# A change to a kernel

A Trainium2 kernel in raw Bass. Each change is traced through the code before it is run; then its result is given, and at the end why.

## The inputs

From the reference program:

~~~python
kernel_name = 'mk_adj_resnorm_d4_adj_r2_d1d8d0'
~~~

The reference program's inputs, by name, type and shape:

~~~text
x: float32 [16, 512, 64]
adj: float32 [512, 512]
L0_gnn_intervention_value: float32 [1, 64]
L0_gnn_W1: float32 [64, 128]
L0_gnn_b1: float32 [64]
L0_gnn_W2: float32 [64, 64]
L0_gnn_b2: float32 [64]
L1_gnn_Wh: float32 [8, 64, 128]
L1_gnn_bh: float32 [8, 128]
L1_gnn_W_out: float32 [1024, 64]
L1_gnn_b_out: float32 [64]
L2_gnn_W: float32 [64, 64]
L3_gnn_weight: float32 [64, 64]
L3_gnn_a: float32 [128, 1]
L3_gnn_bias: float32 [64]
~~~

## The kernel

This version passes the check below. Parts that the changes do not touch are left out, as marked.

~~~python
from contextlib import ExitStack
import concourse.bass as bass
from concourse import mybir
ALU = mybir.AluOpType
ACT = mybir.ActivationFunctionType
AX = mybir.AxisListType
F32 = mybir.dt.float32
F32R = mybir.dt.float32r
I32 = mybir.dt.int32
P = 128
B = 16
N = 512
D = 64
T = N // P
HEADS = 8
HID = 128
LN_EPS = 1e-5
CHUNKS = 4
SLOTS = 4
LAG = 3
LOWEST = -3.0e38
def value_wait(engine, semaphore, value):
    if not (isinstance(value, int) and value <= 0):
        engine.wait_ge(semaphore, value)
def exists(index, total):
    return 0 <= index < total if isinstance(index, int) else True
def gnn_stack_program(nc, x, adj, iv, W1, b1, W2, b2, Wh, bh, Wo, bo, W_l2, W_l3, a_l3, bias_l3, out):
    with ExitStack() as ctx:
        def sb(name, shape, dt=F32):
            return ctx.enter_context(nc.sbuf_tensor(name, shape, dt))
        def sem(name):
            return ctx.enter_context(nc.semaphore(name))
        X = sb("X", [P, T, B * D])
        G = sb("G", [P, B * T * D])
        V = G[:, :].rearrange("p (t c) -> p t c", t=T)
        XT = sb("XT", [P, B * N], F32R)
        A = sb("A", [P, T, N])
# ... lines 38 to 43 left out
        b2_col = sb("b2_col", [P, 1])
        wm_hi = [sb(f"wm_hi{s}", [P, 4, HID], F32R) for s in range(2)]
        wm_lo = [sb(f"wm_lo{s}", [P, 4, HID], F32R) for s in range(2)]
        bb_pair = sb("bb_pair", [P, 2, HID])
# ... lines 48 to 56 left out
        v_st_all = sb("v_st_all", [P, SLOTS, T, 2 * D])
        v_st = [v_st_all[:, s, :, :] for s in range(SLOTS)]
        wm_raw = v_st_all[:, :, :, :].rearrange("p h k o -> p h (k o)")
        v_hi_all = sb("v_hi_all", [P, SLOTS, T, 2 * D], F32R)
        v_lo_all = sb("v_lo_all", [P, SLOTS, T, 2 * D], F32R)
        v_hi = [v_hi_all[:, s, :, :] for s in range(SLOTS)]
        v_lo = [v_lo_all[:, s, :, :] for s in range(SLOTS)]
        GR = T * B
        mean = sb("mean", [P, GR])
        vare = sb("vare", [P, GR])
        root = sb("root", [P, GR])
        rstd = sb("rstd", [P, GR])
        newt = sb("newt", [P, GR])
        newt2 = sb("newt2", [P, GR])
        deg = sb("deg", [P, T])
        dinv = sb("dinv", [P, T])
        x_st_all = sb("x_st_all", [P, 4, T, 2 * D], F32R)
        x_st = [x_st_all[:, s, :, :].rearrange("p t (c d) -> p t c d", c=2) for s in range(4)]
        g_st = sb("g_st", [P, T, D])
        hf = sb("hf", [P, 2, N])
        hr = sb("hr", [P, 2, N], F32R)
        hl = sb("hl", [P, 2, N], F32R)
        hb = sb("hb", [P, 2, T, D])
        hb_hi = x_st_all
        hb_lo = sb("hb_lo", [P, 4, T, HID], F32R)
        xs = sb("xs", [P, N], F32R)
        sc = sb("sc", [P, 4, N])
        ex = sb("ex", [P, 4, N])
        pr = sb("pr", [P, 4, N])
        pT = sb("pT", [P, 2, T, N])
        pT_hi = v_hi_all[:, :, :, :].rearrange("p s t c -> p (s t c)").rearrange("p (u m n) -> p u m n", u=2, m=T)
        pT_lo = v_lo_all[:, :, :, :].rearrange("p s t c -> p (s t c)").rearrange("p (u m n) -> p u m n", u=2, m=T)
        pT_flat = pT[:, :, :, :].rearrange("p u m n -> p (u m n)")
        pT_left = pT_flat[:, 0:T * N].rearrange("p (u m n) -> p u m n", u=2, m=T)
        hb_heads = pT_flat[:, T * N:2 * T * N].rearrange("p (s t c) -> p s t c", s=4, t=T)
        AT = pT[:, 0, :, :]
        w_dup = ex[0:D, 0, :].rearrange("p (j c k) -> p j c k", j=4, c=2)
        whT = sc[:, 0:2, :]
        t1, lr = ex[:, 0:2, :], ex[:, 2:4, :]
        es = sb("es", [P, 2, T, 2])
        vT_sb = [ex[:, s, :] for s in range(SLOTS)]
        eT_sb = [sc[:, s, :] for s in range(SLOTS)]
        hT_sb = [pr[:, s, :] for s in range(SLOTS)]
        rel = sb("rel", [P, N])
        share = sb("share", [P, T, D])
        z = sb("z", [P, N])
        mx = sb("mx", [P, 4])
        ng = sb("ng", [P, 4])
        cc = sb("cc", [P, 4])
        ls = sb("ls", [P, 2, T])
        rc = sb("rc", [P, 2, T])
        y = sb("y", [P, T, D])
        y2 = share
        banks = [ctx.enter_context(nc.psum_tensor(f"bank{i}", [P, N], F32)) for i in range(8)]
        s_x = sem("s_x")
        s_v = sem("s_v")
        s_iv = sem("s_iv")
        s_adj = sem("s_adj")
        s_w0 = sem("s_w0")
        s_wts = sem("s_wts")
        s_ones = sem("s_ones")
        s_wdup_pe = sem("s_wdup_pe")
        s_bd0 = sem("s_bd0")
        s_bd = sem("s_bd")
        s_idp = sem("s_idp")
# ... lines 122 to 164 left out
        CB = B // CHUNKS
        STEPS = 3
        GROUPS0 = 1 + 4 * STEPS
        class AttentionPhase:
            def __init__(self, kind, units, k):
                self.kind, self.units, self.tiles, self.k = kind, units, units * T, k
                self.h_pe = sem(f"{kind}_h_pe")
                self.hf = sem(f"{kind}_hf")
                self.hb = sem(f"{kind}_hb")
                self.mx = sem(f"{kind}_mx")
                self.neg = sem(f"{kind}_neg")
                self.E = sem(f"{kind}_E")
                self.T = sem(f"{kind}_T")
                self.PT = sem(f"{kind}_PT")
                self.rec = sem(f"{kind}_rec")
                self.AV = sem(f"{kind}_AV")
                self.z = sem(f"{kind}_z")
                if kind == "outer":
                    self.stage = sem(f"{kind}_stage")
                if kind != "last":
                    self.hr = sem(f"{kind}_hr")
                    self.hl = sem(f"{kind}_hl")
                    self.S = sem(f"{kind}_S")
                    self.cc = sem(f"{kind}_cc")
                    self.P = sem(f"{kind}_P")
                if kind != "outer":
                    self.hn_pe = sem(f"{kind}_hn_pe")
                if kind != "heads":
                    self.y = sem(f"{kind}_y")
                if kind == "heads":
                    self.xs = sem(f"{kind}_xs")
                    self.wm_hi = sem(f"{kind}_wm_hi")
                    self.wm = sem(f"{kind}_wm")
                    self.rel = sem(f"{kind}_rel")
                    self.hb_hi = sem(f"{kind}_hb_hi")
                    self.hb_lo = sem(f"{kind}_hb_lo")
                    self.PT_lo = sem(f"{kind}_PT_lo")
                    self.share = sem(f"{kind}_share")
                    self.G_pe = sem(f"{kind}_G_pe")
                    self.G = sem(f"{kind}_G")
                if kind == "last":
                    self.es_pe = sem(f"{kind}_es_pe")
                    self.es = sem(f"{kind}_es")
                    self.t1 = sem(f"{kind}_t1")
                    self.lr = sem(f"{kind}_lr")
        heads = AttentionPhase("heads", B * HEADS, HID)
        outer = AttentionPhase("outer", B, D)
        last = AttentionPhase("last", B, D)
        def iterations(engine, units, body):
            pairs = units // 2
            for i in (-1, 0, 1):
                body(i, i % 2)
            with engine.Fori(1, pairs // 2 - 1) as r:
                for p in (0, 1):
                    body(2 * r + p, p)
            for i in range(pairs - 2, pairs + 2):
                body(i, i % 2)
        def squares(c):
            return G[:, c * T * CB * D:(c + 1) * T * CB * D].rearrange("p (t c) -> p t c", t=T)
        def x_chunk(c):
            return X[:, :, c * CB * D:(c + 1) * CB * D]
        def wm_raw_pair(i):
            return wm_raw[:, :, :].rearrange("p h k -> p (h k)")[:, bass.ds(i // B * (4 * HID), 4 * HID)]
        def batch_of(ph, i, unit_in_pair):
            carry, u = divmod(unit_in_pair, 2)
            return (i + carry) % B if ph.kind == "heads" else 2 * (i + carry) + u
        block = ctx.enter_context(nc.Block())
        @block.sync
        def _(sp):
# ... lines 234 to 239 left out
            sp.dma_start(V[0:1, 0, :].rearrange("a (b d) -> a b d", b=B),
                         iv.unsqueeze(1).to_broadcast([1, B, D])).then_inc(s_iv, 16)
            sp.dma_start(bo_bc[:, :], bo.partition_broadcast(P)).then_inc(s_wts, 16)
            sp.dma_start(bias3_bc[:, :], bias_l3.partition_broadcast(P)).then_inc(s_wts, 16)
# ... lines 244 to 252 left out
            def load_biases(i):
                if exists(i, pairs):
                    value_wait(sp, heads.hb, 2 * i)
                    sp.dma_start(bb_pair[:, :, :], bh[bass.ds(i // B * 2, 2), :].rearrange("(a u) o -> a (u o)", a=1)
                                 .to_broadcast([P, 2 * HID])).then_inc(s_bb, 16)
            def load_projection(i, u):
                if exists(i, pairs):
                    value_wait(sp, heads.G_pe, 2 * i + u - 1)
                    sp.dma_start(wo_slot[u][:, :], Wo[bass.ds((i // B * 2 + u) * HID, HID), :])\
                      .then_inc(s_wo[u], 16)
            def head_weights(i):
                load_projection(i - 2, 0)
                load_biases(i)
                load_projection(i - 2, 1)
# ... lines 267 to 279 left out
        def _(pool):
            def after_wait():
                pool.nop(nofuse=True)
# ... lines 283 to 288 left out
            for i in range(B // 2 // SLOTS):
                for s in range(SLOTS):
# ... lines 291 to 295 left out
                    pool.tensor_tensor(v_lo[s][:, :, :], vs, v_hi[s][:, :, :].bitcast(F32),
                                       ALU.subtract).then_inc(s_l0_stage[s], 1)
            pool.wait_ge(s_wts, 16 * N_WTS)
            pool.tensor_copy(W3_hi[:, :, :], W3_sb[:, :, :]).then_inc(s_w3, 1)
            pool.wait_ge(s_w3, 1)
            pool.tensor_tensor(W3_lo[:, :, :], W3_sb[:, :, :], W3_hi[:, :, :].bitcast(F32),
                               ALU.subtract).then_inc(s_w3, 1)
            def attention(ph):
                def body(i, p):
                    for k in range(8):
                        u, t = k // T, k % T
                        q, n = 2 * i + u, 8 * i + k
                        other = (u + 1) % 2
                        if exists(n, ph.tiles):
                            value_wait(pool, ph.mx, n + 1)
                            value_wait(pool, ph.E if ph.kind == "last" else ph.P, n - 3)
                            after_wait()
                            slot = slice(k % 4, k % 4 + 1)
                            pool.tensor_scalar(ng[:, slot], mx[:, slot], -1.0, None, ALU.mult).then_inc(ph.neg, 1)
                            if ph.kind != "last":
                                pool.tensor_scalar(cc[:, slot], mx[:, slot], 0.0, None, ALU.is_equal)\
                                    .then_inc(ph.cc, 1)
                        if t == 0 and ph.kind == "heads" and exists(q - 4, ph.units):
                            value_wait(pool, ph.share, q - 3)
                            after_wait()
                            gs = G[:, bass.ds(batch_of(ph, i, u - 4) * T * D, T * D)]
                            pool.tensor_tensor(gs, gs, share[:, :, :].rearrange("p t d -> p (t d)"), ALU.add)\
                                .then_inc(ph.G, 1)
                        if t == 1 and ph.kind == "heads" and exists(q, ph.units):
                            value_wait(pool, ph.hb_hi, q + 1)
                            after_wait()
                            pool.tensor_tensor(hb_lo[:, 2 * p:2 * p + 2, 2 * u:2 * u + 2, :],
                                               hb_heads[:, 2 * p:2 * p + 2, 2 * u:2 * u + 2, :],
                                               hb_hi[:, 2 * p:2 * p + 2, 2 * u:2 * u + 2, :].bitcast(F32),
                                               ALU.subtract).then_inc(ph.hb_lo, 1)
                        if t == 2 and ph.kind != "last" and exists(q + 1, ph.units):
                            value_wait(pool, ph.hr, q + 2)
                            after_wait()
                            pool.tensor_tensor(hl[0:ph.k, other, :], hf[0:ph.k, other, :],
                                               hr[0:ph.k, other, :].bitcast(F32), ALU.subtract).then_inc(ph.hl, 1)
                        if t == 2 and ph.kind == "outer" and exists(q + 2, ph.units):
                            value_wait(pool, ph.h_pe, q + 2)
                            after_wait()
                            pool.tensor_copy(g_st[:, :, :], G[:, bass.ds(batch_of(ph, i, u + 2) * T * D, T * D)]
                                             .rearrange("p (t d) -> p t d", t=T)).then_inc(ph.stage, 1)
                        if t == 3 and u == 0 and ph.kind == "heads" and exists(i + 1, ph.units // 2):
                            value_wait(pool, ph.wm_hi, i + 2)
                            after_wait()
                            pool.tensor_tensor(wm_lo[1 - p][:, :, :].rearrange("p k o -> p (k o)"),
                                               wm_raw_pair(i + 1),
                                               wm_hi[1 - p][:, :, :].rearrange("p k o -> p (k o)").bitcast(F32),
                                               ALU.subtract).then_inc(ph.wm, 1)
                if ph.kind == "outer":
                    pool.wait_ge(heads.G, heads.units)
                iterations(pool, ph.units, body)
            def low_half_x(j):
                def body(i):
                    for s in range(4):
                        value_wait(pool, s_xt_hi[j], 4 * i + s + 1)
                        after_wait()
                        pool.tensor_tensor(x_st[s][:, :, 1, :], X[:, :, bass.ds((4 * i + s) * D, D)],
                                           x_st[s][:, :, 0, :].bitcast(F32), ALU.subtract).then_inc(s_xt_st[j], 1)
                body(0)
                if j == 0:
# ... lines 360 to 364 left out
                    for t in range(T):
                        pool.wait_ge(s_at2_hi, t + 1)
                        pool.tensor_tensor(AT_lo[:, t, :], AT[:, t, :], AT_hi[:, t, :].bitcast(F32),
                                           ALU.subtract).then_inc(s_at2_lo, 1)
                with pool.Fori(1, B // 4) as i:
                    body(i)
            low_half_x(0)
            attention(heads)
            attention(outer)
            for i in range(B // 2 // SLOTS):
                for s in range(SLOTS):
                    pool.wait_ge(s_l2_hi[s], i + 1)
                    pool.tensor_tensor(v_lo[s][:, :, :], v_st[s][:, :, :], v_hi[s][:, :, :].bitcast(F32),
                                       ALU.subtract).then_inc(s_l2_stage[s], 1)
            pool.wait_ge(s_deg, 1)
            for t in range(T):
# ... lines 381 to 385 left out
        def _(act):
# ... lines 387 to 390 left out
            for j, w in enumerate((W1[:, 0:D], W1[:, D:2 * D], W2, W_l2)):
                act.dma_start(w_dup[:, j, :, :], w.unsqueeze(1).to_broadcast([D, 2, D])).then_inc(s_w0, 16)
            for c in range(2):
                act.dma_start(b1_col[c * D:(c + 1) * D, :], b1.rearrange("(p a) -> p a", a=1)).then_inc(s_w0, 16)
                act.dma_start(b2_col[c * D:(c + 1) * D, :], b2.rearrange("(p a) -> p a", a=1)).then_inc(s_w0, 16)
            for mt in range(T):
                act.wait_ge(s_at_pe, mt + 1)
                nc.scalar.copy(AT[:, mt, :], banks[mt][:, :]).then_inc(s_at, 1)
                nc.scalar.copy(AT_hi[:, mt, :], banks[mt][:, :]).then_inc(s_at_hi, 1)
            for h in range(2):
                act.wait_ge(s_whT_pe, h + 1)
                nc.scalar.copy(whT[:, h, :], banks[5 + h][:, :]).then_inc(s_whT, 1)
            act.wait_ge(s_iv, 16)
            for s in range(SLOTS):
                act.copy(v_hi[s][:, :, :], V[:, :, s * 2 * D:(s + 1) * 2 * D]).then_inc(s_l0_sthi[s], 1)
            def square(j, c):
                act.wait_ge(s_centered, j * CHUNKS + c + 1)
                act.activation(squares(c), x_chunk(c), ACT.Square).then_inc(s_squared, 1)
            def take_root(j, c):
                act.wait_ge(s_var, j * CHUNKS + c + 1)
                act.activation(root[:, c * T * CB:(c + 1) * T * CB], vare[:, c * T * CB:(c + 1) * T * CB],
                               ACT.Sqrt).then_inc(s_root, 1)
            def evacuate_x(j, b):
                act.wait_ge(s_xt_pe[j], b + 1)
                act.copy(XT[:, b * N:(b + 1) * N], banks[b % 4][:, :]).then_inc(s_xt[j], 1)
            def high_half_x(j, c):
                act.wait_ge(s_normed, 2 * j * CHUNKS + c + 1)
                for b in range(c * CB, (c + 1) * CB):
                    if b >= 4:
                        evacuate_x(j, b - 4)
                    act.copy(x_st[b % 4][:, :, 0, :], X[:, :, b * D:(b + 1) * D]).then_inc(s_xt_hi[j], 1)
            for i in range(B // 2 // SLOTS):
                for g in range(GROUPS0 - 1):
                    step = (g - 1) % 4
                    for s in range(SLOTS):
# ... lines 426 to 430 left out
                        if g == 0:
                            act.copy(vT_sb[s], bank[:, :]).then_inc(s_l0_ev[s], 1)
                        elif step == 0:
                            act.copy(eT_sb[s], bank[:, :]).then_inc(s_l0_ev[s], 1)
                        elif step == 1:
                            act.activation(hT_sb[s], bank[:, :], ACT.Relu, bias=b1_col[:, 0:1])\
                               .then_inc(s_l0_ev[s], 1)
                        elif step == 2:
                            act.activation(vT_sb[s], bank[:, :], ACT.Identity, bias=b2_col[:, 0:1])\
                               .then_inc(s_l0_ev[s], 1)
                        else:
                            act.copy(v_hi[s][:, :, :], bank[:, :].rearrange("p (t c) -> p t c", t=T))\
                               .then_inc(s_l0_hi[s], 1)
                    if i == 0 and g == 1:
                        act.wait_ge(s_deg, 1)
                        act.activation(root[:, 0:T], deg[:, :], ACT.Sqrt).then_inc(s_deg, 1)
                    if i == B // 2 // SLOTS - 1:
                        if g == 3:
                            for t in range(SLOTS):
                                act.wait_ge(s_l0_pe[t], GROUPS0 * i + 2)
                        if g in (3, 4):
                            square(0, g - 3)
                        if g in (5, 6):
                            take_root(0, g - 5)
                        if g == 9:
                            high_half_x(0, 0)
            for t in range(T):
                act.wait_ge(s_at2, t + 1)
                act.copy(AT_hi[:, t, :], AT[:, t, :]).then_inc(s_at2_hi, 1)
            def attention(ph):
                kd = ph.k
                def next_features(q, other):
                    value_wait(act, ph.h_pe, q + 2)
                    act.copy(hf[0:kd, other, :], banks[4][0:kd, :]).then_inc(ph.hf, 1)
                    if ph.kind != "last":
                        act.copy(hr[0:kd, other, :], banks[4][0:kd, :]).then_inc(ph.hr, 1)
                def body(i, p):
                    for k in range(8):
                        u, t = k // T, k % T
                        q, n = 2 * i + u, 8 * i + k
                        other = (u + 1) % 2
                        if t == 3 and ph.kind == "heads" and exists(q - 2, ph.units):
                            value_wait(act, ph.AV, q - 1)
                            value_wait(act, ph.z, q - 2)
                            act.activation(rel[:, :], banks[6 + u][:, :], ACT.Relu, scale=0.99).then_inc(ph.rel, 1)
                        if ph.kind == "last" and exists(n, ph.tiles):
                            value_wait(act, ph.es, q + 1)
                            value_wait(act, ph.lr, n - 1)
                            act.activation(t1[:, k % 2, :], banks[u][:, :], ACT.Identity,
                                           bias=es[:, u, t, 0:1]).then_inc(ph.t1, 1)
                        if t == {"heads": None, "outer": 2, "last": 1}[ph.kind] and exists(q + 1, ph.units):
                            next_features(q, other)
                        if exists(n - LAG, ph.tiles):
                            kp = (k - LAG) % 8
                            value_wait(act, ph.T, n - LAG + 1)
                            value_wait(act, ph.AV, (q if t >= LAG else q - 1) - 1)
                            tiles = banks[2 + kp % 2][:, :].rearrange("p (m c) -> p m c", m=T)
                            if ph.kind == "heads" and kp % T >= 2:
                                act.copy(pT_hi[:, kp // T, :, (kp % T - 2) * P:(kp % T - 1) * P], tiles)\
                                   .then_inc(ph.PT, 1)
                            else:
                                whole = pT_left if ph.kind == "heads" else pT
                                act.copy(whole[:, kp // T, :, (kp % T) * P:(kp % T + 1) * P], tiles)\
                                   .then_inc(ph.PT, 1)
                        if t == 2 and ph.kind == "heads" and exists(q + 1, ph.units):
                            next_features(q, other)
                        if t == 1 and ph.kind == "heads" and exists(q, ph.units):
                            value_wait(act, ph.hb, q + 1)
                            act.copy(hb_hi[:, 2 * p:2 * p + 2, 2 * u:2 * u + 2, :],
                                     hb_heads[:, 2 * p:2 * p + 2, 2 * u:2 * u + 2, :]).then_inc(ph.hb_hi, 1)
                        if t == 0 and u == 1 and ph.kind == "heads" and exists(i + 1, ph.units // 2):
                            value_wait(act, ph.hn_pe, 2 * i + 2)
                            act.copy(xs[:, :], XT[:, bass.ds((i + 1) % B * N, N)]).then_inc(ph.xs, 1)
                        if t == 3 and u == 0 and ph.kind == "heads" and exists(i + 1, ph.units // 2):
                            value_wait(act, ph.hn_pe, 2 * i)
                            act.copy(wm_hi[1 - p][:, :, :].rearrange("p k o -> p (k o)"), wm_raw_pair(i + 1))\
                               .then_inc(ph.wm_hi, 1)
                        if ph.kind == "last":
                            if exists(n - 1, ph.tiles):
                                kp = (k - 1) % 8
                                value_wait(act, ph.neg, n)
                                value_wait(act, ph.T, n - 4)
                                value_wait(act, ph.rec, (q if t >= 1 else q - 1) - 1)
                                act.activation(pr[:, kp % 4, :], sc[:, kp % 4, :], ACT.Exp,
                                               bias=ng[:, kp % 4:kp % 4 + 1],
                                               accum_out=ls[:, kp // T, kp % T:kp % T + 1]).then_inc(ph.E, 1)
                        elif exists(n, ph.tiles):
                            value_wait(act, ph.neg, n + 1)
                            value_wait(act, ph.P, n - 3)
                            act.activation(ex[:, k % 4, :], sc[:, k % 4, :], ACT.Exp,
                                           bias=ng[:, k % 4:k % 4 + 1]).then_inc(ph.E, 1)
                iterations(act, ph.units, body)
            def layernorm(j):
                for k in range(CHUNKS + 2):
                    if k < CHUNKS:
                        square(j, k)
                    if 1 <= k <= CHUNKS:
                        take_root(j, k - 1)
                    if j == 1 and k in (2, 3):
                        for s in range((k - 2) * CB // 2, (k - 1) * CB // 2):
                            high_half_values(0, s)
            def high_half_values(i, s):
                act.wait_ge(s_l2_x[s], i + 1)
                act.copy(v_hi[s][:, :, :], v_st[s][:, :, :]).then_inc(s_l2_hi[s], 1)
            def evacuate_product(i, s):
                act.wait_ge(s_l2_pe[s], 2 * i + 1)
                act.copy(eT_sb[s], banks[2 * s][:, :]).then_inc(s_l2_ev[s], 1)
            square(0, 2)
            square(0, 3)
            high_half_x(0, 1)
# ... lines 541 to 546 left out
            attention(heads)
            attention(outer)
            layernorm(1)
            for i in range(B // 2 // SLOTS):
# ... lines 551 to 569 left out
        def _(pe):
            def transpose(to, of, parts=P):
                return pe.transpose(to, of, ident[0:parts, 0:parts])
# ... lines 573 to 599 left out
            def split_product(bank, s):
                for m in range(T):
                    pe.matmul(bank[:, :], v_hi[s][:, m, :], AT_hi[:, m, :], start=(m == 0), stop=False)
                    pe.matmul(bank[:, :], v_hi[s][:, m, :], AT_lo[:, m, :], start=False, stop=False)
                    mm = pe.matmul(bank[:, :], v_lo[s][:, m, :], AT_hi[:, m, :], start=False, stop=(m == T - 1))
                return mm
            pe.wait_ge(s_iv, 16)
            for i in range(B // 2 // SLOTS):
                for g in range(GROUPS0):
                    step = (g - 1) % 4
                    for s in range(SLOTS):
# ... lines 611 to 620 left out
                        elif step == 1:
                            pe.matmul(bank[:, :], w_bd[:, 0, :], vT_sb[s], start=True, stop=False)
                            mm = pe.matmul(bank[:, :], w_bd[:, 1, :], eT_sb[s], start=False, stop=True)
                        elif step == 2:
                            mm = pe.matmul(bank[:, :], w_bd[:, 2, :], hT_sb[s], start=True, stop=True)
                        else:
                            for t in range(T):
                                mm = transpose(bank[:, t * P:(t + 1) * P], vT_sb[s][:, t * P:(t + 1) * P])
# ... lines 629 to 631 left out
            def transposed_x(j):
                def body(i):
                    for s in range(4):
                        value_wait(pe, s_xt_st[j], 4 * i + s + 1)
                        value_wait(pe, s_xt[j], 4 * i + s - 3)
                        pe.nop(nofuse=True)
                        for t in range(T):
                            mm = transpose(banks[s][:, t * P:(t + 1) * P],
                                           x_st[s][:, t, :, :].rearrange("p c d -> p (c d)").bitcast(F32))
                        mm.then_inc(s_xt_pe[j], 1)
                body(0)
                with pe.Fori(1, B // 4) as i:
                    body(i)
                pe.wait_ge(s_xt[j], B)
            def attention(ph):
                kd = ph.k
                def hidden(i, u, q, hi, lo):
                    xt = XT[:, bass.ds(batch_of(ph, i, u + 1) * N, N)]
                    pe.matmul(banks[4][:, :], hi, xt, start=True, stop=False)
                    pe.matmul(banks[4][:, :], lo, xt, start=False, stop=True).then_inc(ph.h_pe, 1)
                def body(i, p):
                    for k in range(8):
                        u, t = k // T, k % T
                        q, n = 2 * i + u, 8 * i + k
                        other = (u + 1) % 2
                        if ph.kind != "last" and exists(n, ph.tiles):
                            value_wait(pe, ph.hr, q + 1)
                            value_wait(pe, ph.hl, q + 1)
                            value_wait(pe, ph.mx, n - 1)
                            high, low = hr[0:kd, u, t * P:(t + 1) * P], hl[0:kd, u, t * P:(t + 1) * P]
                            if ph.kind == "heads":
                                xt = XT[:, bass.ds(batch_of(ph, i, u) * N, N)]
                                pe.matmul(banks[k % 2][:, :], high, xt, start=True, stop=False)
                                pe.matmul(banks[k % 2][:, :], low, xt, start=False, stop=True).then_inc(ph.S, 1)
                            else:
                                pe.matmul(banks[k % 2][:, :], high, hr[0:kd, u, :], start=True, stop=False)
                                pe.matmul(banks[k % 2][:, :], high, hl[0:kd, u, :], start=False, stop=False)
                                pe.matmul(banks[k % 2][:, :], low, hr[0:kd, u, :], start=False, stop=True)\
                                  .then_inc(ph.S, 1)
                        if t == 2 and ph.kind == "last" and exists(q + 1, ph.units):
                            value_wait(pe, ph.hf, q + 2)
                            value_wait(pe, ph.es, q + 1)
                            value_wait(pe, ph.t1, 4 * q)
                            for m in range(T):
                                pe.matmul(banks[5][:, 2 * m:2 * m + 2], hf[0:D, other, m * P:(m + 1) * P],
                                          a_src[:, :], start=True, stop=True)
                            pe.matmul(banks[other][:, :], a_dst_bc[:, :], hf[0:D, other, :],
                                      start=True, stop=True).then_inc(ph.es_pe, 1)
                        if exists(n - LAG, ph.tiles):
                            kp = (k - LAG) % 8
                            value_wait(pe, ph.E if ph.kind == "last" else ph.P, n - LAG + 1)
                            value_wait(pe, ph.PT, n - LAG - 1)
                            if ph.kind == "heads" and kp % T < 2:
                                value_wait(pe, ph.PT_lo, 2 * (q if t == 3 else q - 1) + kp % T - 1)
                            for m in range(T):
                                mm = transpose(banks[2 + kp % 2][:, m * P:(m + 1) * P],
                                               pr[:, kp % 4, m * P:(m + 1) * P])
                            mm.then_inc(ph.T, 1)
                        if t == 3 and ph.kind == "heads" and exists(q + 1, ph.units):
                            w, first = (p, 2) if u == 0 else (1 - p, 0)
                            value_wait(pe, ph.hr, q + 2)
                            value_wait(pe, ph.xs, i + 1 + u)
                            for m in range(2):
                                node = xs[:, (first + m) * P:(first + m + 1) * P]
                                to = banks[4][:, m * 2 * HID:(m + 1) * 2 * HID]
                                pe.matmul(to, node, wm_hi[w][:, 0:2, :].rearrange("p k o -> p (k o)"),
                                          start=True, stop=False)
                                mm = pe.matmul(to, node, wm_lo[w][:, 0:2, :].rearrange("p k o -> p (k o)"),
                                               start=False, stop=True)
                            mm.then_inc(ph.hn_pe, 1)
                        qa, slot, part = (q - 1, other, 0) if t == 3 else (q - 2, u, t + 1)
                        if exists(qa, ph.units):
                            if part == 0:
                                value_wait(pe, ph.PT, 4 * qa + 4)
                                value_wait(pe, ph.hb, 2 * (i + u) if ph.kind == "heads" else qa + 1)
                                value_wait(pe, ph.z, qa - 1)
                            if ph.kind == "heads":
# ... lines 709 to 712 left out
                                left, right = banks[6 + slot][:, 0:N // 2], banks[6 + slot][:, N // 2:N]
                                hs = 2 * p if (u, part) == (1, 0) else 2 * (1 - p) + slot
                                high, low = hb_hi[:, hs, part, :], hb_lo[:, hs, part, :]
                                pe.matmul(left, hb_heads[:, hs, part, :], pT_left[:, slot, part, :],
                                          start=(part == 0), stop=False)
                                pe.matmul(right, high, pT_hi[:, slot, part, :], start=False, stop=False)
                                pe.matmul(right, high, pT_lo[:, slot, part, :], start=False, stop=False)
                                mm = pe.matmul(right, low, pT_hi[:, slot, part, :], start=False,
                                               stop=(part == T - 1))
                            else:
                                for m in range(T):
                                    mm = pe.matmul(banks[6 + slot][:, part * D:(part + 1) * D],
                                                   pT[:, slot, m, part * P:(part + 1) * P], hb[:, slot, m, 0:D],
                                                   start=(m == 0), stop=(m == T - 1))
                            if part == T - 1:
                                mm.then_inc(ph.AV, 1)
                        if t == (0 if ph.kind == "last" else 1) and exists(q + 1, ph.units):
                            if ph.kind == "heads":
                                value_wait(pe, ph.hb, q + 1)
                                value_wait(pe, ph.wm, i + 1 + u)
                                w = p if u == 0 else 1 - p
                                hidden(i, u, q, wm_hi[w][:, 2 + other, :], wm_lo[w][:, 2 + other, :])
                            elif ph.kind == "outer":
                                value_wait(pe, ph.hr, q + 1)
                                value_wait(pe, ph.stage, q + 2)
                                pe.nop(nofuse=True)
                                for m in range(T):
                                    mm = transpose(banks[4][0:D, m * P:(m + 1) * P], g_st[:, m, :])
                                mm.then_inc(ph.h_pe, 1)
                            else:
                                value_wait(pe, ph.hb, q)
                                hidden(i, u, q, W3_hi[:, :, :].rearrange("i c o -> i (c o)"),
                                       W3_lo[:, :, :].rearrange("i c o -> i (c o)"))
                        if t == 2 and ph.kind == "heads" and exists(q - 3, ph.units):
                            value_wait(pe, ph.z, q - 2)
                            value_wait(pe, ph.share, q - 3)
                            value_wait(pe, s_wo[other], 16 * (i - 1 + u))
                            for m in range(T):
                                mm = pe.matmul(banks[5][:, m * D:(m + 1) * D], z[:, m * P:(m + 1) * P],
                                               wo_slot[other][:, :], start=True, stop=True)
                            mm.then_inc(ph.G_pe, 1)
                        if t == 2 and ph.kind == "last" and exists(q, ph.units):
                            value_wait(pe, ph.hf, q + 2 if exists(q + 1, ph.units) else q + 1)
                            value_wait(pe, ph.hb, q)
                            w = kd
                            pe.nop(nofuse=True)
                            for m in range(T):
                                mm = transpose(banks[4][:, m * w:(m + 1) * w], hf[0:kd, u, m * P:(m + 1) * P], kd)
                            mm.then_inc(ph.hn_pe, 1)
                if ph.kind == "outer":
                    pe.wait_ge(heads.G, heads.units)
                if ph.kind == "last":
# ... lines 765 to 768 left out
            attention(heads)
            attention(outer)
            pe.wait_ge(s_at2_hi, T)
            pe.wait_ge(s_at2_lo, T)
            pe.wait_ge(outer.z, outer.units)
            for i in range(B // 2 // SLOTS):
                for s in range(SLOTS):
# ... lines 776 to 778 left out
                for s in range(SLOTS):
                    pe.wait_ge(s_l2_ev[s], 2 * i + 1)
                    for t in range(T):
                        mm = pe.matmul(banks[2 * s + 1][:, t * P:(t + 1) * P], eT_sb[s][:, t * P:(t + 1) * P],
                                       w_bd[:, 3, :], start=True, stop=True)
                    mm.then_inc(s_l2_pe[s], 1)
            for s in range(SLOTS):
# ... lines 786 to 789 left out
        def _(dve):
# ... lines 791 to 794 left out
            for mt in range(T):
                dve.wait_ge(s_at_hi, mt + 1)
                dve.tensor_tensor(AT_lo[:, mt, :], AT[:, mt, :], AT_hi[:, mt, :].bitcast(F32),
                                  ALU.subtract).then_inc(s_at_lo, 1)
            dve.wait_ge(s_wdup_pe, 1)
            dve.wait_ge(s_bd0, 1)
# ... lines 801 to 809 left out
            def chained(ins):
                steps[0] += 1
                ins.then_inc(s_ln_step, 1)
                dve.wait_ge(s_ln_step, steps[0])
            def per_node(a):
                return a.rearrange("p (t b) -> p t b", t=T).unsqueeze(3).to_broadcast([P, T, CB, D])
            def stats(a, c):
                return a[:, c * T * CB:(c + 1) * T * CB]
            def center(j, c):
                x4 = x_chunk(c).rearrange("p t (b d) -> p t b d", d=D)
                m = stats(mean, c)
                chained(dve.tensor_reduce(m.rearrange("p (t b) -> p t b", t=T), x4, AX.X, ALU.add))
                chained(dve.tensor_scalar(m, m, -1.0 / D, None, ALU.mult))
                dve.tensor_tensor(x4, x4, per_node(m), ALU.add).then_inc(s_centered, 1)
            def variance(j, c):
                dve.wait_ge(s_squared, j * CHUNKS + c + 1)
                v = stats(vare, c)
                chained(dve.tensor_reduce(v.rearrange("p (t b) -> p t b", t=T),
                                       squares(c).rearrange("p t (b d) -> p t b d", d=D), AX.X, ALU.add))
                dve.tensor_scalar(v, v, 1.0 / D, LN_EPS, ALU.mult, ALU.add).then_inc(s_var, 1)
            def normalise(j, c):
                x4 = x_chunk(c).rearrange("p t (b d) -> p t b d", d=D)
                r, w = stats(rstd, c), stats(newt, c)
                dve.wait_ge(s_root, j * CHUNKS + c + 1)
                chained(dve.reciprocal(r, stats(root, c)))
                chained(dve.tensor_tensor(w, r, r, ALU.mult))
                chained(dve.tensor_tensor(w, w, stats(vare, c), ALU.mult))
                chained(dve.tensor_scalar(w, w, -0.5, 1.5, ALU.mult, ALU.add))
                chained(dve.tensor_tensor(r, r, w, ALU.mult))
                dve.tensor_tensor(x4, x4, per_node(r), ALU.mult).then_inc(s_normed, 1)
            def scale_values(i, s):
                c = (SLOTS * i + s) * 2 * D
                value_wait(dve, s_l2_stage[s], i)
                for t in range(T):
                    ins = dve.tensor_scalar(v_st[s][:, t, :], X[:, t, c:c + 2 * D],
                                            dinv[:, t:t + 1], None, ALU.mult)
                ins.then_inc(s_l2_x[s], 1)
            def layernorm(j):
                for k in range(CHUNKS + 2):
                    if k < CHUNKS:
                        center(j, k)
                    if 1 <= k <= CHUNKS:
                        variance(j, k - 1)
                    if k >= 2:
                        normalise(j, k - 2)
                        if j == 1:
                            dve.wait_ge(s_normed, j * CHUNKS + k - 1)
                            for p in range(CB // 2):
                                pair = (k - 2) * (CB // 2) + p
                                scale_values(pair // SLOTS, pair % SLOTS)
            for i in range(B // 2 // SLOTS):
                for g in range(GROUPS0):
# ... lines 862 to 890 left out
                    if i == 0 and g == 1:
                        dve.wait_ge(s_wts, 16 * N_WTS)
                        dve.tensor_copy(a_dst_bc[:, :], a_dst[:, 0:1].to_broadcast([D, P])).then_inc(s_adb, 1)
                    if i == 0 and g == 2:
                        dve.wait_ge(s_deg, 2)
# ... lines 896 to 909 left out
            def attention(ph):
                done = ph.share if ph.kind == "heads" else ph.z
                def body(i, p):
                    for k in range(8):
# ... lines 914 to 945 left out
                        if ph.kind != "last" and exists(n - 1, ph.tiles):
# ... lines 947 to 949 left out
                            value_wait(dve, ph.T, n - 4)
                            value_wait(dve, ph.rec, (q if t >= 1 else q - 1) - 1)
                            dve.scalar_tensor_tensor(out=pr[:, kp % 4, :], in0=sc[:, kp % 4, :],
                                                     scalar=cc[:, kp % 4:kp % 4 + 1], in1=ex[:, kp % 4, :],
# ... lines 954 to 980 left out
                        if t == 3 and exists(q - 1, ph.units):
                            value_wait(dve, ph.E if ph.kind == "last" else ph.P, 4 * q)
                            value_wait(dve, done, q - 2)
                            dve.reciprocal(rc[:, other, :], ls[:, other, :]).then_inc(ph.rec, 1)
                        if t == 3 and exists(q - 2, ph.units):
                            if ph.kind == "heads":
# ... lines 987 to 1027 left out
            attention(outer)
            dve.wait_ge(outer.z, outer.units)
            layernorm(1)
            for i in range(B // 2 // SLOTS):
# ... lines 1032 to 1051 left out
_INS = ["x", "adj", "L0_gnn_intervention_value", "L0_gnn_W1", "L0_gnn_b1", "L0_gnn_W2", "L0_gnn_b2",
        "L1_gnn_Wh", "L1_gnn_bh", "L1_gnn_W_out", "L1_gnn_b_out", "L2_gnn_W",
        "L3_gnn_weight", "L3_gnn_a", "L3_gnn_bias"]
_OUTS = [((B, N, D), "float32")]
def kernel(**inputs):
# ... lines 1057 to 1062 left out
    for name in _INS:
        a = _np.ascontiguousarray(inputs[name])
        arrays[f"in_{name}_dram"] = a
        args.append(nc.dram_tensor(f"in_{name}_dram", a.shape, _mybir.dt.from_np(a.dtype), kind="ExternalInput").ap())
    for i, (shape, dtype) in enumerate(_OUTS):
        dt = _mybir.dt.from_np(_np.dtype(dtype))
        args.append(nc.dram_tensor(f"out_{i}_dram", shape, dt, kind="ExternalOutput").ap())
# ... lines 1070 to 1073 left out
~~~

## The check

Each version is built for the chip and then run in the instruction-level simulator with its race detector on. The run must end, and the outputs must be finite and agree with the reference within bounds. A version can fail by a data race, a semaphore race, a deadlock, NaN or inf, wrong values, a read of memory that it has not written, or a refusal by the build. The simulator fills memory that was never written with NaN and refuses most reads of bytes that still belong to an earlier tile.

## Change 1, to the kernel above

~~~diff
--- before.py
+++ after.py
@@ -72,7 +72,6 @@
         dinv = sb("dinv", [P, T])
         x_st_all = sb("x_st_all", [P, 4, T, 2 * D], F32R)
         x_st = [x_st_all[:, s, :, :].rearrange("p t (c d) -> p t c d", c=2) for s in range(4)]
-        g_st = sb("g_st", [P, T, D])
         hf = sb("hf", [P, 2, N])
         hr = sb("hr", [P, 2, N], F32R)
         hl = sb("hl", [P, 2, N], F32R)
@@ -100,6 +99,7 @@
         rel = sb("rel", [P, N])
         share = sb("share", [P, T, D])
         z = sb("z", [P, N])
+        g_st = z[:, :].rearrange("p (t c d) -> p t c d", t=T, c=2)
         mx = sb("mx", [P, 4])
         ng = sb("ng", [P, 4])
         cc = sb("cc", [P, 4])
@@ -180,6 +180,7 @@
                 self.AV = sem(f"{kind}_AV")
                 self.z = sem(f"{kind}_z")
                 if kind == "outer":
+                    self.hh = sem(f"{kind}_hh")
                     self.stage = sem(f"{kind}_stage")
                 if kind != "last":
                     self.hr = sem(f"{kind}_hr")
@@ -208,7 +209,7 @@
                     self.t1 = sem(f"{kind}_t1")
                     self.lr = sem(f"{kind}_lr")
         heads = AttentionPhase("heads", B * HEADS, HID)
-        outer = AttentionPhase("outer", B, D)
+        outer = AttentionPhase("outer", B, 2 * D)
         last = AttentionPhase("last", B, D)
         def iterations(engine, units, body):
             pairs = units // 2
@@ -336,8 +337,9 @@
                         if t == 2 and ph.kind == "outer" and exists(q + 2, ph.units):
                             value_wait(pool, ph.h_pe, q + 2)
                             after_wait()
-                            pool.tensor_copy(g_st[:, :, :], G[:, bass.ds(batch_of(ph, i, u + 2) * T * D, T * D)]
-                                             .rearrange("p (t d) -> p t d", t=T)).then_inc(ph.stage, 1)
+                            pool.tensor_copy(g_st[:, :, :, :], G[:, bass.ds(batch_of(ph, i, u + 2) * T * D, T * D)]
+                                             .rearrange("p (t d) -> p t d", t=T).unsqueeze(2)
+                                             .to_broadcast([P, T, 2, D])).then_inc(ph.stage, 1)
                         if t == 3 and u == 0 and ph.kind == "heads" and exists(i + 1, ph.units // 2):
                             value_wait(pool, ph.wm_hi, i + 2)
                             after_wait()
@@ -519,6 +521,9 @@
                             value_wait(act, ph.P, n - 3)
                             act.activation(ex[:, k % 4, :], sc[:, k % 4, :], ACT.Exp,
                                            bias=ng[:, k % 4:k % 4 + 1]).then_inc(ph.E, 1)
+                        if t == 3 and ph.kind == "outer" and exists(q + 1, ph.units):
+                            value_wait(act, ph.hl, q + 2)
+                            act.copy(hl[0:D, other, :], hr[0:D, other, :]).then_inc(ph.hh, 1)
                 iterations(act, ph.units, body)
             def layernorm(j):
                 for k in range(CHUNKS + 2):
@@ -658,16 +663,17 @@
                             value_wait(pe, ph.hr, q + 1)
                             value_wait(pe, ph.hl, q + 1)
                             value_wait(pe, ph.mx, n - 1)
-                            high, low = hr[0:kd, u, t * P:(t + 1) * P], hl[0:kd, u, t * P:(t + 1) * P]
+                            tile = slice(t * P, (t + 1) * P)
                             if ph.kind == "heads":
                                 xt = XT[:, bass.ds(batch_of(ph, i, u) * N, N)]
-                                pe.matmul(banks[k % 2][:, :], high, xt, start=True, stop=False)
-                                pe.matmul(banks[k % 2][:, :], low, xt, start=False, stop=True).then_inc(ph.S, 1)
+                                pe.matmul(banks[k % 2][:, :], hr[:, u, tile], xt, start=True, stop=False)
+                                pe.matmul(banks[k % 2][:, :], hl[:, u, tile], xt, start=False, stop=True)\
+                                  .then_inc(ph.S, 1)
                             else:
-                                pe.matmul(banks[k % 2][:, :], high, hr[0:kd, u, :], start=True, stop=False)
-                                pe.matmul(banks[k % 2][:, :], high, hl[0:kd, u, :], start=False, stop=False)
-                                pe.matmul(banks[k % 2][:, :], low, hr[0:kd, u, :], start=False, stop=True)\
-                                  .then_inc(ph.S, 1)
+                                value_wait(pe, ph.hh, q + 1)
+                                pe.matmul(banks[k % 2][:, :], hl[:, u, tile], hr[:, u, :], start=True, stop=False)
+                                pe.matmul(banks[k % 2][:, :], hr[D:2 * D, u, tile], hl[D:2 * D, u, :],
+                                          start=False, stop=True).then_inc(ph.S, 1)
                         if t == 2 and ph.kind == "last" and exists(q + 1, ph.units):
                             value_wait(pe, ph.hf, q + 2)
                             value_wait(pe, ph.es, q + 1)
@@ -737,7 +743,8 @@
                                 value_wait(pe, ph.stage, q + 2)
                                 pe.nop(nofuse=True)
                                 for m in range(T):
-                                    mm = transpose(banks[4][0:D, m * P:(m + 1) * P], g_st[:, m, :])
+                                    mm = transpose(banks[4][:, m * P:(m + 1) * P],
+                                                   g_st[:, m, :, :].rearrange("p c d -> p (c d)"))
                                 mm.then_inc(ph.h_pe, 1)
                             else:
                                 value_wait(pe, ph.hb, q)
~~~

### Trace

1. Diff hunks in order.
   - `g_st` loses its own `[P, T, D]` tensor.
   - `g_st` becomes a `[P, T, 2, D]` view of `z`.
   - Semaphore `outer_hh` is added.
   - `outer.k` goes from 64 to 128. This changes `hf[0:kd]`, `hr[0:kd]`, `banks[4][0:kd]` on `act` and `hl[0:ph.k]` on `pool`.
   - The Pool staging copy writes each 64-wide feature row twice.
   - `act` gains a copy of `hr[0:D, other]` into `hl[0:D, other]` at t == 3, counted by `hh`.
   - PE scores for `outer` go from three matmuls (K = 64) to one of K = 128 and one of K = 64 on partitions 64 to 127, into `banks[k % 2]`. The heads branch is respelled.
   - The PE transpose now fills all 128 partitions of `banks[4]`.

2. Shapes. `z` is `[P, 512]` F32, and T·2·D = 4·2·64 = 512, so the view fits exactly. `g_st[:, m, :, :].rearrange("p c d -> p (c d)")` is a contiguous 128 columns. The transpose gives `[128, 128]` in columns m·128 to m·128+127 of bank 4, four times, for 2 KiB per partition. With parts=P, `ident[0:128, 0:128]` is used. Rows 0 to 63 hold hᵀ and rows 64 to 127 hold hᵀ again. The Pool source has a zero-step dimension on a read, in SBUF, with three free dimensions; `per_node` has the same form. Space shrinks by 1 KiB per partition.

3. Does the algebra still give the same score? After `next_features`, `hr` = [high; high] and `hf` = [h; h]. Pool writes `hl` = [low; low]. Then `act.copy(hl[0:D, other, :], hr[0:D, other, :])` makes `hl` = [high; low]. The first matmul, `hl[:, u, tile]` against `hr[:, u, :]`, sums high·high + low·high. The second, `hr[D:2 * D, u, tile]` against `hl[D:2 * D, u, :]`, gives high·low. The total is the old three terms; only summation order differs.

4. Is the second matmul legal? Both operands start at partition 64 with K = 64, which the Trainium skill's TensorE page accepts as a row position (0/32/64/96), provided operand starts agree. Could two row tiles collide in one bank? The skill's PSUM page reports collisions for TensorE writes from different row tiles of one tiling mode. Here the first matmul uses all 128 rows, which overlap rows 64 to 127, so they are not two disjoint tiles of one mode. The next tile goes to the other bank, and a return to this bank waits `ph.mx, n - 1`. The other printed outer matmuls and transposes contract over 128 rows. The first matmul has start=True over the full bank and 128 output partitions, so the second adds to bits set by the first.

5. Operand types: `act.copy` from F32R `hr` to F32R `hl`. The existing `act.copy(xs[:, :], XT[...])` has the same pair of types. A copy of an already rounded value keeps it.

6. Read after write on `hl`, unit 0. At i = -1, u = 1, q = -1: Act t == 2 waits `h_pe` 1, writes `hf` and `hr` (`hr` = 1). Pool t == 2 waits `hr` 1, writes all 128 rows of `hl[:, 0]` (`hl` = 1). Act t == 3 waits `hl` 1 and overwrites rows 0 to 63 (`hh` = 1). That wait also orders Act's read of its own `hr` write, since Pool waited on it. PE at q = 0, t = 0 waits `hr` 1, `hl` 1, `hh` 1. For q = 7, the Act copy serves unit 8 and waits `hl` 9; PE at q = 8 waits `hh` 9. Last: q = 14 serves unit 15, `hh` = 16; at q = 15 `exists(16, 16)` fails on every side. Counts match, with one incrementing engine.

7. Is the slot free when overwritten? Unit q+1 reuses the slot of q-1. The Act write follows `h_pe` q+2, from PE's transpose at q, t == 1, issued after every score matmul of q-1. Matmuls complete in program order per the skill's TensorE page, so their reads of `hl` and `hr` are over. Pool's write of unit q+3 waits `hr` q+4, issued by Act after the `hh` copy of q+1; Act is a strict FIFO. This orders Pool's overwrite after Act's write. `hf`: Pool's subtraction for q-1 precedes its staging of unit q+1, which PE awaits through `stage` q+2.

8. Could the new Act wait close a cycle? At q, t == 3 it waits `hl` q+2. Pool issues that subtraction at q, t == 2, before it issues `neg` 4q+4, which Act has just awaited for E. So for units in range the new wait is already met. For q = -1 there are no tiles: `stage` 1 comes from Pool at q = -2, PE transposes at q = -1, t == 1, Act fills `hr`, Pool fills `hl`. PE's new wait at 4(q+1) needs only Act's finish of E 4q+3, which needs `neg` 4q+4, hence `mx` and score 4q+3, already issued by PE at t == 3, and `P` 4q. Act's transpose evacuation there needs `T` 4q+1 and `AV` q-1, also issued by PE before the new unit. No printed edge runs back to the waiting matmul.

9. `g_st` on top of `z`: is `z` still being read? Heads reads it in the projection at t == 2, ending in `G_pe`. Pool starts outer after `pool.wait_ge(heads.G, heads.units)` with units = 128. `heads.G` follows `heads.share`, the projected result in `share`; DVE's wait between `G_pe` and `share` is in the omitted lines. PE also waits for `heads.G` 128. Within outer, restaging unit q+2 waits `h_pe` q+2, so units 0 to q+1 are transposed. The new view does not weaken this.

10. Does DVE touch `z` during outer, or read `g_st` or `ph.k`? Lines 914 to 945 and 987 to 1027 are left out. The printed users of `z` outside them are the heads projection only, and `y`, `y2 = share` are separate buffers for the node-major results. No fault can be placed on an unseen line; this stays as residual risk.

11. Bank 4 rows 64 to 127: new to outer, but the whole bank was already handed over by `hr`. PE waits `hr` q+1 before the transpose of q+1, and Act's copy to `hf` is issued ahead of the copy to `hr`. Heads' readers of bank 4 predate its last G addition through the attention chain. `last` keeps k = 64.

12. Weighing. The score algebra, counts and slot reuse close on printed lines, and progress as far as the printed edges go. The riskiest access is Pool's staging write into `z`, closed for the printed users by `pool.wait_ge(heads.G, heads.units)`; next is Act's partial overwrite of `hl`, closed by `value_wait(act, ph.hl, q + 2)` and `value_wait(pe, ph.hh, q + 1)`. What remains is a hidden DVE use of `z` in the outer phase, which would show as a race. The forecast is a pass.

Verdict before the run: it passes the check (chance of passing: 83 in 100).

### Result

The version passed the check.

## Why change 1 passed

A near version failed with a data race:

~~~text
RaceCondition: Serialization hazard (Pool instruction with Q7 core 0 reading SBUF partitions 64-79 then Pool instruction with Q7 core 4 reading SBUF partitions 64-79): the earlier instruction is Pool instruction #1520 and engine Pool is only synchronized with Pool instructions through #1519 when the current instruction issues; two Q7 cores both reading, or both writing, the same 16 SBUF partitions at the same time can corrupt data and hang the Pool engine (seen on trn2 hardware). Make the Pool engine wait for the earlier instruction's completion before it issues the current one.
Earlier instruction:
[cut]
~~~

From that version to this one (the hunks that bear on the fault; 4 others are left out):

~~~diff
--- before.py
+++ after.py
@@ -333,8 +333,6 @@
                             value_wait(pool, ph.hr, q + 2)
                             after_wait()
-                            rows = slice(0, P) if ph.kind == "heads" else slice(D, 2 * D)
-                            low = hl[:, other, :] if ph.kind == "heads" else hr_hl[other][rows, :]
-                            pool.tensor_tensor(low, hf[rows, other, :], hr[rows, other, :].bitcast(F32),
-                                               ALU.subtract).then_inc(ph.hl, 1)
+                            pool.tensor_tensor(hl[0:ph.k, other, :], hf[0:ph.k, other, :],
+                                               hr[0:ph.k, other, :].bitcast(F32), ALU.subtract).then_inc(ph.hl, 1)
                         if t == 2 and ph.kind == "outer" and exists(q + 2, ph.units):
                             value_wait(pool, ph.h_pe, q + 2)
@@ -526,4 +522,7 @@
                             act.activation(ex[:, k % 4, :], sc[:, k % 4, :], ACT.Exp,
                                            bias=ng[:, k % 4:k % 4 + 1]).then_inc(ph.E, 1)
+                        if t == 3 and ph.kind == "outer" and exists(q + 1, ph.units):
+                            value_wait(act, ph.hl, q + 2)
+                            act.copy(hl[0:D, other, :], hr[0:D, other, :]).then_inc(ph.hh, 1)
                 iterations(act, ph.units, body)
             def layernorm(j):
~~~

The most fragile place is Pool's subtraction into `hl` for `outer`. The passing version writes `pool.tensor_tensor(hl[0:ph.k, other, :], ...)` with `outer.k` = 2 * D = 128, so it starts at partition 0, as the staging copy and the `ng` and `cc` operations do. Each Q7 core then serves the same 16 partitions in all of them.

The near version used `rows = slice(D, 2 * D)` for `outer`. Cores are counted from the operand's start partition, so core 0 read partitions 64-79. The message names that read as Pool instruction #1520, then core 4 reading 64-79, which fits an operand starting at 0. The later instruction is cut; likely it is the staging copy of `G`, next in the same t == 2 slot, whose `value_wait(pool, ph.h_pe, q + 2)` does not wait for the subtraction.

The hazard rule comes from the message. The Trainium skill's GPSIMD page supports one part of it: consecutive Pool instructions are no barrier between cores. That two cores reading the same partitions is itself a hazard stands only in the message.

The full-height write also puts low values in rows 0 to 63. `act.copy(hl[0:D, other, :], hr[0:D, other, :])` replaces them after `value_wait(act, ph.hl, q + 2)`, and PE waits for `hh`. The kernel before the change used `hl[0:64]`, also starting at 0.

The trace in hindsight. Steps 3 and 6 decided it: the rows become [high; low] for `hl` and [high; high] for `hr`, and the counts recount correctly (`hh` 1 for unit 0, 9 at q = 8, 16 at q = 14). Step 8's `neg` 4q+4 and `P` 4q also hold.

The trace never asked which Q7 core serves which partitions in neighbouring Pool instructions, although step 6 states that Pool writes all 128 rows, the fact that removes the hazard.

Steps 9 and 10 rested on left-out DVE lines, and so did step 11 for the heads-phase readers of bank 4. The pass settles in the simulator the doubt about a hidden DVE use of `z`. For the row-64 matmul into a shared bank it shows that the build accepts it and that the values agree; nothing printed says that the simulator models a bank collision. Neither was run on a chip.

To carry over. When a change moves the start partition of a Pool compute operand, map Q7 cores from that start for it and its Pool neighbours, and look for a completion wait wherever two different cores touch the same 16 partitions.
